# A change to a kernel

A Trainium2 kernel in Tile for eight cores. Each change is traced through the code before it is run; then its result is given, and at the end why.

## The inputs

From the reference program:

~~~python
kernel_name = 'mk_adaln_d1_jaxref_r4_0a29e5'
_drawn_inputs = setup_float32
def setup_float32(seed: int=0):
    np.random.seed(seed)
    _w = jnp.asarray
    def _L0_attn_setup():
        import jax, jax.numpy as jnp
        import numpy as np
        B, C, L = (64, 128, 1024)
        key = jax.random.key(0)
        x = jax.random.normal(key, (B, C, L), dtype=jnp.float32)
        return {'x': x}
    _L0_attn_in = _L0_attn_setup()
    def _L0_ffn_setup():
        import jax, jax.numpy as jnp
        import numpy as np
        D_MODEL = 1024
        D_FF = 2752
        key = jax.random.key(0)
        k1, k2, k3, k4 = jax.random.split(key, 4)
        x = jax.random.normal(k1, (2, 512, D_MODEL), dtype=jnp.float32)
        W_gate = jax.random.normal(k2, (D_FF, D_MODEL), dtype=jnp.float32) * D_MODEL ** (-0.5)
        W_up = jax.random.normal(k3, (D_FF, D_MODEL), dtype=jnp.float32) * D_MODEL ** (-0.5)
        W_down = jax.random.normal(k4, (D_MODEL, D_FF), dtype=jnp.float32) * D_FF ** (-0.5)
        return {'x': x, 'W_gate': W_gate, 'W_up': W_up, 'W_down': W_down}
    _L0_ffn_in = _L0_ffn_setup()
    _L0_c = _w((lambda *s: np.random.randn(*s).astype(np.float32) * 0.05)(2, 1024))
    _L0_wmod = _w((lambda *s: np.random.randn(*s).astype(np.float32) * 0.05)(1024, 6 * 1024) * 1024 ** (-0.5))
    _d = {'L0_attn_x': _L0_attn_in['x'], 'L0_ffn_W_gate': _L0_ffn_in['W_gate'], 'L0_ffn_W_up': _L0_ffn_in['W_up'], 'L0_ffn_W_down': _L0_ffn_in['W_down'], 'L0_c': _L0_c, 'L0_wmod': _L0_wmod}
    _x0 = _d['L0_attn_x']
    _d['L0_attn_x'] = jax.random.normal(jax.random.fold_in(jax.random.key(0), 1), (2, 2048, 1024), dtype=_x0.dtype)
    del _x0
    return _d
def setup_float32(seed=0):
    import zlib
    import numpy as np
    out = dict(_drawn_inputs(seed))
    spreads = {}
    factors = {}
    for name, (base, spread) in spreads.items():
        noise = np.random.default_rng([zlib.crc32(name.encode()), seed]).standard_normal(out[name].shape)
        drawn = base * np.exp(spread * noise) if base else spread * noise
        out[name] = jnp.asarray(drawn.astype(out[name].dtype))
    for name, factor in factors.items():
        out[name] = (out[name] * factor).astype(out[name].dtype)
    return out
def setup_inputs():
    return {k: jnp.asarray(v).astype(jnp.bfloat16) for k, v in setup_float32(0).items()}
~~~

## The kernel

This version passes the check below. Lines that stand in the diff are not repeated here, as marked.

~~~python
import numpy as np
import concourse.bass as bass
import concourse.tile as tile
from concourse import mybir
from concourse.masks import make_identity
ALL = ("core_a", "core_b", "hbm")
BF = mybir.dt.bfloat16
F32 = mybir.dt.float32
ACTF = mybir.ActivationFunctionType
ALU = mybir.AluOpType
GROUPS = [list(range(8))]
NB = 8
NJ = 21
LEFT = 64
CHUNKS = [[0, 1, 2, 3, 4], [5, 6, 7, 8, 9], [10, 11, 12, 13, 14], [15, 16, 17, 18, 19, 20, 21]]
WDCH = [list(range(0, 11)), list(range(11, 22))]
def input_shard_spec():
    return {
        "L0_attn_x": (None, ALL, None),
# ... lines 20 to 26 stand in the diff
    x_d = ins["L0_attn_x"]
    wg_d = ins["L0_ffn_W_gate"]
    wu_d = ins["L0_ffn_W_up"]
    wd_d = ins["L0_ffn_W_down"]
# ... lines 31 to 38 stand in the diff
    with big as big, per as per, wrk as wrk, tc.tile_pool(name="drp", bufs=1, space=bass.MemoryType.DRAM) as drp:
        A0 = 0
        B0 = 45056
        C0 = B0 + 47104
        D0 = C0 + 22528
        def tl(pool, shape, dt, name, **k):
# ... lines 45 to 118 stand in the diff
            qaa = tl(big, [128, 2, 1024], BF, "qaa", offset=C0)
            qab = tl(big, [128, 2, 1024], BF, "qab", offset=C0 + 4096)
            qbb = tl(big, [128, 2, 1024], BF, "qbb", offset=C0 + 8192)
# ... lines 122 to 151 stand in the diff
                for j in CHUNKS[i]:
                    for w_sb in (wg_sb, wu_sb):
                        if j < NJ:
                            blocks.append((off, 128, w_sb[:, j * 128:(j + 1) * 128], ident[:]))
                            off += 128
                        else:
                            blocks.append((off, LEFT, w_sb[0:LEFT, NJ * 128:NJ * 128 + 128], ident[0:LEFT, 0:LEFT]))
# ... lines 159 to 165 stand in the diff
                    e = grp[-1][0] + grp[-1][1]
                    evac(stage[i][:, o0:e], pt[:, 0:e - o0])
            def transpose_wd(i):
# ... lines 169 to 175 stand in the diff
                            nc.tensor.transpose(pt[:, k, :], src, ident[:])
                        else:
                            nc.tensor.transpose(pt[0:LEFT, k, :], wd_sb[:, NJ * 128:2752], ident[:])
                    full = [j for j in grp if j < NJ]
                    evac(stage_d[i][:, g:g + len(full), :], pt[:, 0:len(full), :])
                    if len(full) < len(grp):
# ... lines 182 to 191 stand in the diff
                with tc.collective(replica_groups=GROUPS, shared_outs=[wgu[i][:] for i in idx], sems=len(idx), stream="w") as cc:
                    incs = []
                    for s, i in zip(cc.sems, idx):
# ... lines 195 to 275 stand in the diff
            T1 = tl(per, [128, 3, 8], F32, "T1")
            nc.vector.tensor_tensor(S3[:], Q[:, 0:3, :], K1[:], op=ALU.mult)
            nc.vector.tensor_tensor(S3[:], S3[:], K4[:], op=ALU.add)
            for q, K in ((3, K2), (4, K3)):
                nc.vector.tensor_tensor(T1[:], K[:], Q[:, q:q + 1, :].to_broadcast([128, 3, 8]), op=ALU.mult)
                nc.vector.tensor_tensor(S3[:], S3[:], T1[:], op=ALU.add)
            M = tl(per, [128, 2, 8], F32, "M")
            E = tl(per, [128, 2, 2, 8], F32, "E")
            nc.vector.tensor_tensor(M[:], S3[:, 0:2, :], S3[:, 1:3, :], op=ALU.max)
            nc.vector.tensor_tensor(E[:, 0], S3[:, 0:2, :], M[:], op=ALU.subtract)
            nc.vector.tensor_tensor(E[:, 1], S3[:, 1:3, :], M[:], op=ALU.subtract)
            nc.scalar.activation(E[:], E[:], ACTF.Exp, scale=float(2048.0 ** -0.5))
            nc.vector.tensor_tensor(M[:], E[:, 0], E[:, 1], op=ALU.add)
            nc.vector.reciprocal(M[:], M[:])
            nc.vector.tensor_tensor(M[:], M[:], g1[:], op=ALU.mult)
            kap = tl(per, [128, 2, 8], F32, "kap")
# ... lines 292 to 315 stand in the diff
                nc.vector.tensor_tensor(w[:], x1T[:, blk, :], mean[:], op=ALU.subtract)
# ... lines 317 to 325 stand in the diff
                for i, ch in enumerate(CHUNKS):
                    if j in ch:
                        return wgu[i], (j - ch[0]) * 256
            j = 0
            first = 3
            groups = [list(range(first))] + [[j] for j in range(first, NJ)]
            for grp in groups:
                pg = {}
                for j in grp:
                    pg[j] = (tl(ps, [128, 512], F32, "pg", tag="mm", bufs=6), tl(ps, [128, 512], F32, "pu", tag="mm", bufs=6))
                for r in range(NB):
                    for j in grp:
                        wt, o = wcol(j)
                        nc.tensor.matmul(pg[j][0][:], wt[:, r, o:o + 128], h2[:, r, :], start=(r == 0), stop=(r == 7))
                        nc.tensor.matmul(pg[j][1][:], wt[:, r, o + 128:o + 256], h2[:, r, :], start=(r == 0), stop=(r == 7))
                for j in grp:
                    sg = tl(wrk, [128, 512], BF, "sg", tag="t512", bufs=5)
                    nc.scalar.activation(sg[:], pg[j][0][:], ACTF.Silu)
                    nc.vector.tensor_tensor(actv[:, j, :], pg[j][1][:], sg[:], op=ALU.mult)
            wt, o = wcol(21)
            pl = tl(ps, [128, 512], F32, "pl", tag="mm", bufs=6)
            for r in range(NB):
                nc.tensor.matmul(pl[:], wt[:, r, o:o + 128], h2[:, r, :], start=(r == 0), stop=(r == 7))
            sg = tl(wrk, [128, 512], BF, "sg", tag="t512", bufs=5)
            up = tl(wrk, [64, 512], BF, "up", tag="up", bufs=1)
            nc.scalar.activation(sg[0:64, :], pl[0:64, :], ACTF.Silu)
            nc.scalar.copy(up[:], pl[64:128, :])
            nc.vector.tensor_tensor(actv[0:64, 21, :], up[:], sg[0:64, :], op=ALU.mult)
            wd = [tl(big, [128, 8, 11, 128], BF, f"wd{i}", offset=A0 + 22528 * i) for i in range(2)]
            with tc.collective(replica_groups=GROUPS, shared_outs=[wd[0][:], wd[1][:]], sems=2, stream="w") as cc:
                incs = []
                for i in range(2):
                    incs.append(cc.remote_dma_broadcast_einops(
                        wd[i][:].rearrange("p r a b -> p r (a b)"), stage_d[i][:].rearrange("p a b -> p (a b)"),
                        remote_sem=cc.sems[i], repeat="R p f -> S p R f"))
                for i in range(2):
                    cc.wait_inc(cc.sems[i], incs[i], acquire=[wd[i][:]])
            x1k = tl(big, [128, 4, 1024], BF, "x1k", offset=D0)
            for t in range(4):
                pt = tl(ps, [128, 1024], BF, "ptx", tag="tr", bufs=2)
                for blk in range(NB):
                    nc.tensor.transpose(pt[:, blk * 128:(blk + 1) * 128], x1T[:, blk, t * 128:(t + 1) * 128], ident[:])
                nc.vector.tensor_copy(x1k[:, t, :], pt[:])
            gb = tl(per, [128, 2, 1024], F32, "gb")
# ... lines 370 to 376 stand in the diff
            nc.vector.tensor_copy(g2r[:], pgt[:])
            gbd = drp.tile([2, 1024], F32, name="gbd")
            nc.sync.dma_start(gbd[:].rearrange("b (k p) -> (b k) p", p=128), g2r[:])
            for b in range(2):
                nc.sync.dma_start(gb[:, b, :], gbd[b:b + 1, :].to_broadcast([128, 1024]))
            for t in range(4):
                b = t // 2
                ob = tl(wrk, [128, 1024], BF, "ob", tag="ob", bufs=2)
                for h in range(2):
                    po = tl(ps, [128, 512], F32, "po", tag="mm", bufs=6)
                    for j in range(22):
                        kk = 128 if j < NJ else LEFT
                        nc.tensor.matmul(po[:], actv[0:kk, j, t * 128:(t + 1) * 128],
                                         wd[j // 11][0:kk, 4 * h:4 * h + 4, j % 11, :], start=(j == 0), stop=(j == 21))
                    tmp = tl(wrk, [128, 512], BF, "tmp", tag="t512", bufs=5)
                    nc.vector.tensor_tensor(tmp[:], po[:], gb[:, b, 512 * h:512 * (h + 1)], op=ALU.mult)
                    nc.vector.tensor_tensor(ob[:, 512 * h:512 * (h + 1)], tmp[:], x1k[:, t, 512 * h:512 * (h + 1)], op=ALU.add)
                rec = tl(big, [128, 8, 1024], BF, f"rec{t}", offset=B0 + 16384 * (t % 2))
                with tc.collective(replica_groups=GROUPS, shared_outs=[rec[:]], sems=1, stream="o") as cc:
                    inc = cc.remote_dma_broadcast_einops(rec[:], ob[:], remote_sem=cc.sems[0], repeat="R p f -> S p R f")
                    cc.wait_inc(cc.sems[0], inc, acquire=[rec[:]])
                nc.sync.dma_start(
                    out[b].rearrange("(r t p) d -> t p r d", r=8, t=2)[t % 2], rec[:])
~~~

## The check

Each version is built for the chip and then run in the instruction-level simulator with its race detector on. The run must end, and the outputs must be finite and agree with the reference within bounds. A version can fail by a data race, a semaphore race, a deadlock, NaN or inf, wrong values, a read of memory that it has not written, or a refusal by the build. The simulator fills memory that was never written with NaN and refuses most reads of bytes that still belong to an earlier tile. Tile gives a tile its slot at its first write; tiles of one tag take their slots in the order in which the code first writes them, while other ready work may be reordered; a deadlock over slots is found when the kernel is built.

## Change 1, to the kernel above

~~~diff
--- before.py
+++ after.py
@@ -20,7 +20,6 @@
         "L0_ffn_W_gate": (None, ALL),
         "L0_ffn_W_up": (None, ALL),
         "L0_ffn_W_down": (ALL, None),
-        "L0_wmod": (None, ALL),
     }
 def kernel(tc, ins, outs):
     nc = tc.nc
@@ -31,8 +30,8 @@
     c_d = ins["L0_c"]
     wm_d = ins["L0_wmod"]
     out = outs[0]
-    sel_d = nc.inline_tensor(np.tile(np.eye(5, dtype=np.float32), (8, 1)), name="sel_tab")
-    id16_d = nc.inline_tensor(np.kron(np.eye(8), np.tile(np.eye(2), (2, 1))).astype(np.float32), name="id16_tab")
+    sel_d = nc.inline_tensor(np.tile(np.eye(4, dtype=np.float32), (8, 1)), name="sel_tab")
+    hl_d = nc.inline_tensor(np.kron(np.eye(8), np.tile(np.eye(2), (2, 1))).astype(np.float32), name="hl_tab")
     big = tc.tile_pool(name="big", bufs=1)
     per = tc.tile_pool(name="per", bufs=1)
     wrk = tc.tile_pool(name="wrk", bufs=3)
@@ -45,74 +44,87 @@
             return pool.tile(shape, dt, name=name, **k)
         ch_cols = [sum(256 if j < NJ else 128 for j in ch) for ch in CHUNKS]
         ch_off = [A0, A0 + 20480, B0, B0 + 20480]
+        nc.scalar.preload_act_table_set("natural_log_exp_and_others")
         c_sb = tl(per, [16, 128], BF, "c_sb")
         nc.scalar.dma_start(c_sb[:], c_d[:, :].rearrange("b (k p) -> (b k) p", p=128))
+        sel = tl(per, [32, 4], F32, "sel")
+        hl = tl(per, [32, 16], F32, "hl")
+        nc.scalar.dma_start(sel[:], sel_d[:, :])
+        nc.scalar.dma_start(hl[:], hl_d[:, :])
+        pid = nc.sync.partition_id()
         xs = tl(big, [128, 4, 1024], BF, "xs", offset=B0)
-        for b in range(2):
-            for t in range(2):
-                nc.sync.dma_start(xs[:, b * 2 + t, :], x_d[b, t * 128:(t + 1) * 128, :])
-        wm = tl(big, [128, 8, 768], BF, "wm", offset=B0 + 8192)
-        for h in range(2):
-            nc.scalar.dma_start(
-                wm[:, 4 * h:4 * h + 4, :],
-                wm_d[512 * h:512 * (h + 1), :].rearrange("(k p) c -> p k c", p=128))
-        sel = tl(per, [40, 5], F32, "sel")
-        id16 = tl(per, [32, 16], F32, "id16")
-        nc.scalar.dma_start(sel[:], sel_d[:, :])
-        nc.scalar.dma_start(id16[:], id16_d[:, :])
-        ident = tl(per, [128, 128], BF, "ident")
-        make_identity(nc, ident[:])
-        oh = tl(per, [128, 5, 5], BF, "oh")
-        nc.vector.memset(oh[:], 0.0)
-        for q in range(5):
-            nc.vector.memset(oh[:, q, q:q + 1], 1.0)
-        ones = tl(per, [128, 128], BF, "ones")
-        nc.vector.memset(ones[:], 1.0 / 1024.0)
+        xorder = [0, 2, 1, 3]
+        for i in xorder:
+            nc.sync.dma_start(xs[:, i, :], x_d[i // 2, (i % 2) * 128:(i % 2 + 1) * 128, :])
+        wm = [tl(big, [128, 8, 384], BF, f"wm{h}", offset=B0 + 8192 + 6144 * h) for h in range(2)]
+        def load_wm(h):
+            for u in range(2):
+                nc.sync.dma_start(
+                    wm[h][:, 4 * u:4 * u + 4, :],
+                    wm_d[512 * u:512 * (u + 1), bass.ds(pid * 384 + 3072 * h, 384)].rearrange("(k p) c -> p k c", p=128))
         wg_sb = tl(big, [128, NJ * 128 + 128], BF, "wg_sb", offset=D0)
         wu_sb = tl(big, [128, NJ * 128 + 128], BF, "wu_sb", offset=D0 + 5632)
         wd_sb = tl(per, [128, 2752], BF, "wd_sb")
+        def load_gu(j0, j1):
+            for w_sb, w_d in ((wg_sb, wg_d), (wu_sb, wu_d)):
+                v = w_d[0:NJ * 128, :].rearrange("(p j) d -> p j d", j=NJ)
+                nc.sync.dma_start(w_sb[:, j0 * 128:j1 * 128].rearrange("p (j d) -> p j d", d=128), v[:, j0:j1, :])
+        load_wm(0)
+        load_gu(0, 5)
+        load_wm(1)
+        load_gu(5, NJ)
         for w_sb, w_d in ((wg_sb, wg_d), (wu_sb, wu_d)):
-            nc.sync.dma_start(
-                w_sb[:, 0:NJ * 128],
-                w_d[0:NJ * 128, :].rearrange("(p j) d -> p (j d)", j=NJ))
             nc.sync.dma_start(w_sb[0:LEFT, NJ * 128:NJ * 128 + 128], w_d[NJ * 128:2752, :])
         nc.sync.dma_start(wd_sb[:], wd_d[:, :])
+        ident = tl(per, [128, 128], BF, "ident")
+        make_identity(nc, ident[:])
+        oh = tl(per, [128, 32], BF, "oh")
+        nc.vector.memset(oh[:], 0.0)
+        nc.vector.memset(oh[:, 0:1], 1.0)
+        ones = tl(per, [128, 128], BF, "ones")
+        nc.vector.memset(ones[:], 1.0 / 1024.0)
+        epst = tl(per, [128, 1], F32, "epst")
+        nc.vector.memset(epst[:], 1e-5)
+        stage = [tl(per, [128, ch_cols[i]], BF, f"stage{i}") for i in range(4)]
+        stage_d = [tl(per, [128, 11, 128], BF, f"stage_d{i}") for i in range(2)]
         psA = tc.tile_pool(name="psA", bufs=1, space=bass.MemoryType.PSUM)
         with psA as ps:
-            th = tl(per, [16, 128], F32, "th")
-            nc.scalar.activation(th[:], c_sb[:], ACTF.Exp, scale=-1.0)
+            def trt(shape, dt, name):
+                return tl(ps, shape, dt, name, tag="tr", bufs=2)
+            def rowt(name):
+                return tl(ps, [128, 512], F32, name, tag="row", bufs=2)
+            ps_c = trt([128, 16], BF, "ps_c")
+            nc.tensor.transpose(ps_c[:], c_sb[:], ident[0:16, 0:16])
+            cT = tl(per, [128, 16], F32, "cT")
+            th = tl(per, [128, 16], F32, "th")
+            scT = tl(per, [128, 2, 16], BF, "scT")
+            nc.vector.tensor_copy(cT[:], ps_c[:])
+            nc.scalar.activation(th[:], cT[:], ACTF.Exp, scale=-1.0)
             nc.vector.tensor_scalar(th[:], th[:], 1.0, None, op0=ALU.add)
             nc.vector.reciprocal(th[:], th[:])
-            nc.vector.tensor_tensor(th[:], th[:], c_sb[:], op=ALU.mult)
-            sc = tl(per, [16, 2, 128], BF, "sc")
-            nc.vector.tensor_copy(sc[:, 0, :], th[:])
-            nc.vector.tensor_tensor(sc[:, 1, :], th[:], sc[:, 0, :], op=ALU.subtract)
-            ps_sc = tl(ps, [128, 2, 16], BF, "ps_sc", tag="tr", bufs=2)
-            for u in range(2):
-                nc.tensor.transpose(ps_sc[:, u, :], sc[:, u, :], ident[0:16, 0:16])
-            scT = tl(per, [128, 4, 8], BF, "scT")
-            nc.vector.tensor_copy(scT[:].rearrange("p b k -> p (b k)"), ps_sc[:].rearrange("p b k -> p (b k)"))
-            ps_mod = tl(ps, [4, 1024], F32, "ps_mod", tag="row", bufs=1)
-            for k in range(8):
-                nc.tensor.matmul(ps_mod[:, 0:512], scT[:, :, k], wm[:, k, 0:512], start=(k == 0), stop=(k == 7))
-                nc.tensor.matmul(ps_mod[:, 512:768], scT[:, :, k], wm[:, k, 512:768], start=(k == 0), stop=(k == 7))
-            modrow = tl(per, [4, 768], F32, "modrow")
-            nc.scalar.copy(modrow[:], ps_mod[:, 0:768])
-            modG = tl(per, [32, 768], F32, "modG")
-            with tc.collective(replica_groups=GROUPS, shared_outs=[modG[:]], sems=1, stream="mod") as cc:
-                inc = cc.remote_dma_broadcast_einops(modG[:], modrow[:], remote_sem=cc.sems[0], repeat="R b f -> S (R b) f")
-                cc.wait_inc(cc.sems[0], inc, acquire=[modG[:]])
+            nc.vector.tensor_tensor(th[:], th[:], cT[:], op=ALU.mult)
+            nc.vector.tensor_copy(scT[:, 0, :], th[:])
+            nc.vector.tensor_tensor(scT[:, 1, :], th[:], scT[:, 0, :], op=ALU.subtract)
+            scv = scT[:].rearrange("p u (b k) -> p (u b) k", k=8)
             z = tl(big, [128, 4, 1024], BF, "z", offset=B0 + 20480)
-            epst = tl(per, [128, 1], F32, "epst")
-            nc.vector.memset(epst[:], 1e-5)
             mv = tl(per, [128, 4, 2], F32, "mv")
             rs = tl(per, [128, 4], F32, "rs")
-            for i in range(4):
-                st = tl(wrk, [128, 2, 6], F32, "st", tag="st")
-                for h in range(2):
-                    nc.vector.bn_stats(st[:, h, :], xs[:, i, 512 * h:512 * (h + 1)])
-                nc.vector.bn_aggr(mv[:, i, :], st[:].rearrange("p a b -> p (a b)"))
-                nc.scalar.activation(rs[:, i:i + 1], mv[:, i, 1:2], ACTF.Ln, bias=epst[:])
+            junk = tl(big, [128, 1024], BF, "junk", offset=C0 + 20480)
+            nm = tl(per, [128, 2], F32, "nm")
+            for n, i in enumerate(xorder):
+                if n == 2:
+                    nc.scalar.activation(junk[:], xs[:, i, :], ACTF.Copy, accum_out=nm[:, 0:1])
+                    nc.vector.tensor_scalar(mv[:, i, 0:1], nm[:, 0:1], 1.0 / 1024.0, None, op0=ALU.mult)
+                    nc.vector.tensor_scalar(nm[:, 1:2], nm[:, 0:1], -1.0 / 1024.0, None, op0=ALU.mult)
+                    nc.scalar.activation(junk[:], xs[:, i, :], ACTF.Square, bias=nm[:, 1:2], accum_out=mv[:, i, 1:2])
+                    sc = 1.0 / 1024.0
+                else:
+                    st = tl(wrk, [128, 2, 6], F32, "st", tag="st")
+                    for h in range(2):
+                        nc.vector.bn_stats(st[:, h, :], xs[:, i, 512 * h:512 * (h + 1)])
+                    nc.vector.bn_aggr(mv[:, i, :], st[:].rearrange("p a b -> p (a b)"))
+                    sc = 1.0
+                nc.scalar.activation(rs[:, i:i + 1], mv[:, i, 1:2], ACTF.Ln, bias=epst[:], scale=sc)
                 nc.scalar.activation(rs[:, i:i + 1], rs[:, i:i + 1], ACTF.Exp, scale=-0.5)
                 nc.vector.tensor_scalar(z[:, i, :], xs[:, i, :], mv[:, i, 0:1], rs[:, i:i + 1],
                                         op0=ALU.subtract, op1=ALU.mult)
@@ -122,30 +134,123 @@
             for t in range(2):
                 nc.scalar.activation(qaa[:, t, :], z[:, t, :], ACTF.Square)
                 nc.vector.tensor_tensor(qab[:, t, :], z[:, t, :], z[:, 2 + t, :], op=ALU.mult)
-                nc.scalar.activation(qbb[:, t, :], z[:, 2 + t, :], ACTF.Square)
-            ps_st = tl(ps, [5, 1024], F32, "ps_st", tag="row", bufs=1)
-            for h in range(2):
-                n = 0
-                for t in range(2):
-                    for q, src in ((3, z[:, t, :]), (0, qaa[:, t, :]), (4, z[:, 2 + t, :]), (1, qab[:, t, :]), (2, qbb[:, t, :])):
-                        nc.tensor.matmul(ps_st[:, 512 * h:512 * (h + 1)], oh[:, q, :], src[:, 512 * h:512 * (h + 1)],
-                                         start=(n == 0), stop=(n == 9))
-                        n += 1
-            strow = tl(per, [5, 1024], F32, "strow")
-            nc.scalar.copy(strow[:], ps_st[:])
-            stG = tl(per, [40, 1024], F32, "stG")
+                if t == 0:
+                    nc.scalar.activation(qbb[:, t, :], z[:, 2 + t, :], ACTF.Square)
+                else:
+                    nc.vector.tensor_tensor(qbb[:, t, :], z[:, 2 + t, :], z[:, 2 + t, :], op=ALU.mult)
+            SA, CA, GA = range(3)
+            def mod_rows(h):
+                pm = rowt(f"pm{h}")
+                for k in range(8):
+                    nc.tensor.matmul(pm[0:4, 0:384], scv[:, :, k], wm[h][:, k, :], start=(k == 0), stop=(k == 7))
+                row = tl(per, [4, 384], F32, f"modrow{h}")
+                nc.scalar.copy(row[:], pm[0:4, 0:384])
+                G = tl(per, [32, 384], F32, f"modG{h}")
+                with tc.collective(replica_groups=GROUPS, shared_outs=[G[:]], sems=1, stream=f"mod{h}") as cc:
+                    inc = cc.remote_dma_broadcast_einops(G[:], row[:], remote_sem=cc.sems[0], repeat="R b f -> S (R b) f")
+                    cc.wait_inc(cc.sems[0], inc, acquire=[G[:]])
+                return G
+            def mod_cols(h, G):
+                pc = trt([128, 3, 16], F32, f"pc{h}")
+                for j in range(3):
+                    nc.tensor.matmul(pc[:, j, :], G[:, j * 128:(j + 1) * 128], hl[:], start=True, stop=True)
+                m = tl(per, [128, 2, 3, 8], F32, f"mod{h}")
+                for b in range(2):
+                    nc.vector.tensor_copy(
+                        m[:, b].rearrange("p c k -> p (c k)").rearrange("p (r j) -> p r j", j=3),
+                        pc[:].rearrange("p j (r b) -> p b r j", b=2)[:, b])
+                return m
+            G0 = mod_rows(0)
+            sp = [rowt("sp0"), rowt("sp1"), trt([128, 512], F32, "sp2")]
+            for t in range(2):
+                for g, src in ((3, z[:, t, :]), (4, z[:, 2 + t, :]), (1, qab[:, t, :]), (0, qaa[:, t, :]), (2, qbb[:, t, :])):
+                    for h in range(2):
+                        dst = sp[h][32 * g:32 * g + 32, :] if g < 4 else sp[2][32 * h:32 * h + 32, :]
+                        nc.tensor.matmul(dst, oh[:], src[:, 512 * h:512 * (h + 1)], start=(t == 0), stop=(t == 1),
+                                         tile_position=(0, 32 * (g if g < 4 else h)))
+            strow = tl(per, [128, 1536], F32, "strow")
+            nc.gpsimd.memset(strow[64:128, 1024:1536], 0.0)
+            nc.scalar.copy(strow[:, 0:512], sp[0][:])
+            nc.vector.tensor_copy(strow[:, 512:1024], sp[1][:])
+            nc.scalar.copy(strow[0:64, 1024:1536], sp[2][0:64, :])
+            stG = tl(per, [32, 1536], F32, "stG")
             with tc.collective(replica_groups=GROUPS, shared_outs=[stG[:]], sems=1, stream="stat") as cc:
-                inc = cc.remote_dma_broadcast_einops(stG[:], strow[:], remote_sem=cc.sems[0], repeat="R q f -> S (R q) f")
+                inc = cc.remote_dma_broadcast_einops(stG[:], strow[0:128:32, :], remote_sem=cc.sems[0], repeat="R q f -> S (R q) f")
                 cc.wait_inc(cc.sems[0], inc, acquire=[stG[:]])
-            stage = [tl(per, [128, ch_cols[i]], BF, f"stage{i}") for i in range(4)]
-            stage_d = [tl(per, [128, 11, 128], BF, f"stage_d{i}") for i in range(2)]
+            mod = mod_cols(0, G0)
+            def clamp(dst, src, shape):
+                m = tl(wrk, shape, F32, "cl_m", tag="cl_m")
+                s = tl(wrk, shape, F32, "cl_s", tag="cl_s")
+                nc.vector.scalar_tensor_tensor(m[:], src, -1.0, src, op0=ALU.mult, op1=ALU.max)
+                nc.vector.tensor_scalar(m[:], m[:], 0.25, None, op0=ALU.max)
+                nc.vector.tensor_scalar(s[:], src, 0.0, 2.0, op0=ALU.is_ge, op1=ALU.mult)
+                nc.vector.scalar_tensor_tensor(dst, s[:], -1.0, m[:], op0=ALU.add, op1=ALU.mult)
+            A1 = tl(per, [128, 2, 8], F32, "A1")
+            nc.vector.tensor_scalar(A1[:], mod[:, :, CA, :], 1.0, None, op0=ALU.add)
+            hT = tl(big, [128, NB, 512], BF, "hT", offset=B0 + 28672)
+            Dt = tl(big, [128, NB, 256], BF, "Dt", offset=C0 + 12288)
+            for blk in range(0, NB, 2):
+                pt = trt([128, 2, 512], BF, "ptz")
+                for u in range(2):
+                    for i in range(4):
+                        nc.tensor.transpose(pt[:, u, i * 128:(i + 1) * 128], z[:, i, (blk + u) * 128:(blk + u + 1) * 128], ident[:])
+                for u in range(2):
+                    k = blk + u
+                    nc.scalar.activation(hT[:, k, 0:256], pt[:, u, 0:256], ACTF.Identity,
+                                         bias=mod[:, 0, SA, k:k + 1], scale=A1[:, 0, k:k + 1])
+                    nc.vector.tensor_scalar(hT[:, k, 256:512], pt[:, u, 256:512], A1[:, 1, k:k + 1], mod[:, 1, SA, k:k + 1],
+                                            op0=ALU.mult, op1=ALU.add)
+                    nc.gpsimd.tensor_tensor(Dt[:, k, :], hT[:, k, 256:512], hT[:, k, 0:256], op=ALU.subtract)
+            g1 = tl(per, [128, 2, 8], F32, "g1")
+            clamp(g1[:], mod[:, :, GA, :], [128, 2, 8])
+            gg = tl(per, [128, 2, 8], F32, "gg")
+            nc.vector.tensor_scalar(gg[:], g1[:], 2.0, None, op0=ALU.mult)
+            dg = tl(per, [128, 2, NB, 128], BF, "dg")
+            for k in range(NB):
+                for b in range(2):
+                    nc.vector.tensor_scalar(dg[:, b, k, :], ident[:], gg[:, b, k:k + 1], None, op0=ALU.mult)
+            K1 = tl(per, [128, 3, 8], F32, "K1")
+            K2 = tl(per, [128, 3, 8], F32, "K2")
+            K3 = tl(per, [128, 3, 8], F32, "K3")
+            K4 = tl(per, [128, 3, 8], F32, "K4")
+            Aa, Ab, sa_, sb_ = A1[:, 0, :], A1[:, 1, :], mod[:, 0, SA, :], mod[:, 1, SA, :]
+            nc.gpsimd.memset(K2[:, 2, :], 0.0)
+            nc.gpsimd.memset(K3[:, 0, :], 0.0)
+            V = nc.vector
+            V.tensor_tensor(K1[:, 0, :], Aa, Aa, op=ALU.mult)
+            V.tensor_tensor(K1[:, 1, :], Aa, Ab, op=ALU.mult)
+            V.tensor_tensor(K1[:, 2, :], Ab, Ab, op=ALU.mult)
+            V.scalar_tensor_tensor(K2[:, 0, :], Aa, 2.0, sa_, op0=ALU.mult, op1=ALU.mult)
+            V.tensor_tensor(K2[:, 1, :], Aa, sb_, op=ALU.mult)
+            V.tensor_tensor(K3[:, 1, :], Ab, sa_, op=ALU.mult)
+            V.scalar_tensor_tensor(K3[:, 2, :], Ab, 2.0, sb_, op0=ALU.mult, op1=ALU.mult)
+            V.scalar_tensor_tensor(K4[:, 0, :], sa_, 2048.0, sa_, op0=ALU.mult, op1=ALU.mult)
+            V.scalar_tensor_tensor(K4[:, 1, :], sa_, 2048.0, sb_, op0=ALU.mult, op1=ALU.mult)
+            V.scalar_tensor_tensor(K4[:, 2, :], sb_, 2048.0, sb_, op0=ALU.mult, op1=ALU.mult)
+            NP = 4
+            base = tl(per, [128, NB - NP, 512], BF, "base")
+            xb = []
+            def base_block(k, last):
+                p = tl(ps, [128, 512], F32, f"xb{k}", tag="xb", bufs=NP)
+                for i in range(4):
+                    nc.tensor.matmul(p[:, i * 128:(i + 1) * 128], xs[:, i, k * 128:(k + 1) * 128], ident[:], start=True, stop=False,
+                                     skip_group_check=True)
+                for b in range(2):
+                    nc.tensor.matmul(p[:, 256 * b:256 * (b + 1)], dg[:, b, k, :], hT[:, k, 256 * b:256 * (b + 1)], start=False, stop=last,
+                                     skip_group_check=True)
+                return p
+            for k in range(NP, NB):
+                p = base_block(k, True)
+                nc.scalar.copy(base[:, k - NP, :], p[:])
+            for k in range(NP):
+                xb.append(base_block(k, False))
             nev = [0]
             def evac(dst, src):
                 nev[0] += 1
                 if nev[0] % 2:
+                    nc.scalar.copy(dst, src)
+                else:
                     nc.vector.tensor_copy(dst, src)
-                else:
-                    nc.scalar.copy(dst, src)
             def transpose_chunk(i):
                 blocks = []
                 off = 0
@@ -159,7 +264,7 @@
                             off += LEFT
                 while blocks:
                     grp, blocks = blocks[:7], blocks[7:]
-                    pt = tl(ps, [128, 1024], BF, "pt", tag="tr", bufs=2)
+                    pt = trt([128, 1024], BF, "ptw")
                     o0 = grp[0][0]
                     for (o, n, src, idn) in grp:
                         nc.tensor.transpose(pt[:, o - o0:o - o0 + n], src, idn)
@@ -169,7 +274,7 @@
                 js = WDCH[i]
                 for g in range(0, 11, 6):
                     grp = js[g:g + 6]
-                    pt = tl(ps, [128, 8, 128], BF, "pt", tag="tr", bufs=2)
+                    pt = trt([128, 8, 128], BF, "ptd")
                     for k, j in enumerate(grp):
                         if j < NJ:
                             src = wd_sb[:, 0:NJ * 128].rearrange("p (q j) -> p j q", j=NJ)[:, j, :]
@@ -182,10 +287,6 @@
                         nc.vector.memset(stage_d[i][:, g + len(full), :], 0.0)
                         nc.vector.tensor_copy(stage_d[i][0:LEFT, g + len(full), :], pt[0:LEFT, len(full), :])
             wgu = [None] * 4
-            for i in range(4):
-                transpose_chunk(i)
-            for i in range(2):
-                transpose_wd(i)
             def send_chunks(idx):
                 for i in idx:
                     wgu[i] = tl(big, [128, 8, ch_cols[i]], BF, f"wgu{i}", offset=ch_off[i])
@@ -195,81 +296,15 @@
                         incs.append(cc.remote_dma_broadcast_einops(wgu[i][:], stage[i][:], remote_sem=s, repeat="R p f -> S p R f"))
                     for s, i, inc in zip(cc.sems, idx, incs):
                         cc.wait_inc(s, inc, acquire=[wgu[i][:]])
+            transpose_chunk(0)
+            transpose_chunk(1)
             send_chunks([0, 1])
-            xT = tl(big, [128, NB, 512], BF, "xT", offset=B0 + 28672)
-            zT = tl(big, [128, NB, 512], BF, "zT", offset=B0 + 36864)
-            for (dst, src) in ((xT, xs), (zT, z)):
-                for blk in range(0, NB, 2):
-                    pt = tl(ps, [128, 2, 512], BF, "pt2", tag="tr", bufs=2)
-                    for u in range(2):
-                        for i in range(4):
-                            nc.tensor.transpose(pt[:, u, i * 128:(i + 1) * 128], src[:, i, (blk + u) * 128:(blk + u + 1) * 128], ident[:])
-                    evac(dst[:, blk:blk + 2, :], pt[:])
-            ps_mc = tl(ps, [128, 6, 16], F32, "ps_mc", tag="col", bufs=1)
-            for j in range(6):
-                nc.tensor.matmul(ps_mc[:, j, :], modG[:, j * 128:(j + 1) * 128], id16[:], start=True, stop=True)
-            mod = tl(per, [128, 2, 6, 8], F32, "mod")
-            for b in range(2):
-                nc.vector.tensor_copy(
-                    mod[:, b].rearrange("p c k -> p (c k)").rearrange("p (r j) -> p r j", j=6),
-                    ps_mc[:].rearrange("p j (r b) -> p b r j", b=2)[:, b])
-            SA, CA, GA, SB, CB, GB = range(6)
-            def clamp(dst, src, shape):
-                m = tl(wrk, shape, F32, "cl_m", tag="cl_m")
-                s = tl(wrk, shape, F32, "cl_s", tag="cl_s")
-                nc.vector.scalar_tensor_tensor(m[:], src, -1.0, src, op0=ALU.mult, op1=ALU.max)
-                nc.vector.tensor_scalar(m[:], m[:], 0.25, None, op0=ALU.max)
-                nc.vector.tensor_scalar(s[:], src, 0.0, 2.0, op0=ALU.is_ge, op1=ALU.mult)
-                nc.vector.scalar_tensor_tensor(dst, s[:], -1.0, m[:], op0=ALU.add, op1=ALU.mult)
-            A1 = tl(per, [128, 2, 8], F32, "A1")
-            nc.vector.tensor_scalar(A1[:], mod[:, :, CA, :], 1.0, None, op0=ALU.add)
-            A2 = tl(per, [128, 2, 8], F32, "A2")
-            nc.vector.tensor_scalar(A2[:], mod[:, :, CB, :], 1.0, None, op0=ALU.add)
-            g1 = tl(per, [128, 2, 8], F32, "g1")
-            clamp(g1[:], mod[:, :, GA, :], [128, 2, 8])
-            S1 = mod[:, :, SA, :]
-            al = tl(per, [128, 2, 8], F32, "al")
-            ga2 = tl(per, [128, 2, 8], F32, "ga2")
-            nc.vector.scalar_tensor_tensor(al[:], g1[:], 2.0, A1[:], op0=ALU.mult, op1=ALU.mult)
-            nc.vector.scalar_tensor_tensor(ga2[:], g1[:], 2.0, S1, op0=ALU.mult, op1=ALU.mult)
-            nA = tl(per, [128, 8], F32, "nA")
-            nc.vector.tensor_scalar(nA[:], A1[:, 0, :], -1.0, None, op0=ALU.mult)
-            ds = tl(per, [128, 8], F32, "ds")
-            nc.vector.tensor_tensor(ds[:], mod[:, 1, SA, :], mod[:, 0, SA, :], op=ALU.subtract)
-            K1 = tl(per, [128, 3, 8], F32, "K1")
-            K2 = tl(per, [128, 3, 8], F32, "K2")
-            K3 = tl(per, [128, 3, 8], F32, "K3")
-            K4 = tl(per, [128, 3, 8], F32, "K4")
-            Aa, Ab, sa_, sb_ = A1[:, 0, :], A1[:, 1, :], mod[:, 0, SA, :], mod[:, 1, SA, :]
-            V = nc.gpsimd
-            V.memset(K2[:, 2, :], 0.0)
-            V.memset(K3[:, 0, :], 0.0)
-            V.tensor_tensor(K1[:, 0, :], Aa, Aa, op=ALU.mult)
-            V.tensor_tensor(K1[:, 1, :], Aa, Ab, op=ALU.mult)
-            V.tensor_tensor(K1[:, 2, :], Ab, Ab, op=ALU.mult)
-            nc.vector.scalar_tensor_tensor(K2[:, 0, :], Aa, 2.0, sa_, op0=ALU.mult, op1=ALU.mult)
-            V.tensor_tensor(K2[:, 1, :], Aa, sb_, op=ALU.mult)
-            V.tensor_tensor(K3[:, 1, :], Ab, sa_, op=ALU.mult)
-            nc.vector.scalar_tensor_tensor(K3[:, 2, :], Ab, 2.0, sb_, op0=ALU.mult, op1=ALU.mult)
-            nc.vector.scalar_tensor_tensor(K4[:, 0, :], sa_, 2048.0, sa_, op0=ALU.mult, op1=ALU.mult)
-            nc.vector.scalar_tensor_tensor(K4[:, 1, :], sa_, 2048.0, sb_, op0=ALU.mult, op1=ALU.mult)
-            nc.vector.scalar_tensor_tensor(K4[:, 2, :], sb_, 2048.0, sb_, op0=ALU.mult, op1=ALU.mult)
-            base = tl(big, [128, NB, 512], BF, "base", offset=C0 + 12288)
-            Dt = tl(big, [128, NB, 256], BF, "Dt", offset=B0)
+            G1 = mod_rows(1)
+            ps_q = trt([128, 5, 8], F32, "ps_q")
             for blk in range(NB):
-                u = tl(wrk, [128, 512], BF, "u", tag="t512", bufs=5)
-                for b in range(2):
-                    nc.scalar.activation(u[:, 256 * b:256 * (b + 1)], zT[:, blk, 256 * b:256 * (b + 1)], ACTF.Identity,
-                                         bias=ga2[:, b, blk:blk + 1], scale=al[:, b, blk:blk + 1])
-                nc.vector.tensor_tensor(base[:, blk, :], u[:], xT[:, blk, :], op=ALU.add)
-                v = tl(wrk, [128, 256], BF, "v", tag="v")
-                nc.vector.tensor_scalar(v[:], zT[:, blk, 256:512], A1[:, 1, blk:blk + 1], ds[:, blk:blk + 1],
-                                        op0=ALU.mult, op1=ALU.add)
-                nc.vector.scalar_tensor_tensor(Dt[:, blk, :], zT[:, blk, 0:256], nA[:, blk:blk + 1], v[:],
-                                               op0=ALU.mult, op1=ALU.add)
-            ps_q = tl(ps, [128, 5, 8], F32, "ps_q", tag="col", bufs=1)
-            for blk in range(NB):
-                nc.tensor.matmul(ps_q[:, :, blk], stG[:, blk * 128:(blk + 1) * 128], sel[:], start=True, stop=True)
+                nc.tensor.matmul(ps_q[:, 0:4, blk], stG[:, blk * 128:(blk + 1) * 128], sel[:], start=True, stop=True)
+            for u in range(4):
+                nc.tensor.matmul(ps_q[:, 4, u:8:4], stG[:, 1024 + u * 128:1024 + (u + 1) * 128], sel[:, 0:2], start=True, stop=True)
             Q = tl(per, [128, 5, 8], F32, "Q")
             nc.vector.tensor_copy(Q[:], ps_q[:])
             S3 = tl(per, [128, 3, 8], F32, "S3")
@@ -292,24 +327,41 @@
             nc.vector.tensor_tensor(kap[:, 0, :], E[:, 1, 0, :], M[:, 0, :], op=ALU.mult)
             nc.vector.scalar_tensor_tensor(kap[:, 1, :], E[:, 0, 1, :], -1.0, M[:, 1, :], op0=ALU.mult, op1=ALU.mult)
             x1T = tl(per, [128, NB, 512], BF, "x1T")
-            ps_m = tl(ps, [128, 512], F32, "ps_m", tag="lnm", bufs=1)
-            ps_v = tl(ps, [128, 512], F32, "ps_v", tag="lnv", bufs=1)
-            for blk in range(NB):
-                for b in range(2):
-                    nc.vector.scalar_tensor_tensor(x1T[:, blk, 256 * b:256 * (b + 1)], Dt[:, blk, :], kap[:, b, blk:blk + 1],
-                                                   base[:, blk, 256 * b:256 * (b + 1)], op0=ALU.mult, op1=ALU.add)
+            ps_m = rowt("ps_m")
+            ps_v = rowt("ps_v")
+            dk = tl(per, [128, 2, NP, 128], BF, "dk")
+            for n, k in enumerate([0, 4, 1, 5, 2, 6, 3, 7]):
                 sq = tl(wrk, [128, 512], BF, "sq", tag="sq", bufs=2)
-                nc.scalar.activation(sq[:], x1T[:, blk, :], ACTF.Square)
-                nc.tensor.matmul(ps_m[:], ones[:], x1T[:, blk, :], start=(blk == 0), stop=(blk == NB - 1))
-                nc.tensor.matmul(ps_v[:], ones[:], sq[:], start=(blk == 0), stop=(blk == NB - 1))
+                if k < NP:
+                    for b in range(2):
+                        if b == 0:
+                            nc.vector.tensor_scalar(dk[:, b, k, :], ident[:], kap[:, b, k:k + 1], None, op0=ALU.mult)
+                        else:
+                            nc.scalar.mul(dk[:, b, k, :], ident[:], kap[:, b, k:k + 1])
+                        nc.tensor.matmul(xb[k][:, 256 * b:256 * (b + 1)], dk[:, b, k, :], Dt[:, k, :], start=False, stop=True,
+                                         skip_group_check=True)
+                    nc.scalar.copy(x1T[:, k, :], xb[k][:])
+                    nc.vector.tensor_tensor(sq[:], x1T[:, k, :], x1T[:, k, :], op=ALU.mult)
+                else:
+                    for b in range(2):
+                        nc.vector.scalar_tensor_tensor(x1T[:, k, 256 * b:256 * (b + 1)], Dt[:, k, :], kap[:, b, k:k + 1],
+                                                       base[:, k - NP, 256 * b:256 * (b + 1)], op0=ALU.mult, op1=ALU.add)
+                    nc.scalar.activation(sq[:], x1T[:, k, :], ACTF.Square)
+                nc.tensor.matmul(ps_m[:], ones[:], x1T[:, k, :], start=(n == 0), stop=(n == NB - 1))
+                nc.tensor.matmul(ps_v[:], ones[:], sq[:], start=(n == 0), stop=(n == NB - 1))
             mean = tl(per, [128, 512], BF, "mean")
             msq = tl(per, [128, 512], F32, "msq")
             rst = tl(per, [128, 512], BF, "rst")
             nc.scalar.activation(msq[:], ps_m[:], ACTF.Square)
-            nc.scalar.copy(mean[:], ps_m[:])
+            nc.vector.tensor_copy(mean[:], ps_m[:])
             nc.vector.tensor_tensor(msq[:], ps_v[:], msq[:], op=ALU.subtract)
             nc.scalar.activation(msq[:], msq[:], ACTF.Ln, bias=epst[:])
             nc.scalar.activation(rst[:], msq[:], ACTF.Exp, scale=-0.5)
+            nc.scalar.preload_act_table_set("silu_and_others")
+            mod2 = mod_cols(1, G1)
+            SB, CB, GB = range(3)
+            A2 = tl(per, [128, 2, 8], F32, "A2")
+            nc.vector.tensor_scalar(A2[:], mod2[:, :, CB, :], 1.0, None, op0=ALU.add)
             h2 = tl(per, [128, NB, 512], BF, "h2")
             for blk in range(NB):
                 w = tl(wrk, [128, 512], BF, "w", tag="t512", bufs=5)
@@ -317,9 +369,13 @@
                 nc.vector.tensor_tensor(w[:], w[:], rst[:], op=ALU.mult)
                 for b in range(2):
                     nc.vector.tensor_scalar(h2[:, blk, 256 * b:256 * (b + 1)], w[:, 256 * b:256 * (b + 1)],
-                                            A2[:, b, blk:blk + 1], mod[:, b, SB, blk:blk + 1], op0=ALU.mult, op1=ALU.add)
+                                            A2[:, b, blk:blk + 1], mod2[:, b, SB, blk:blk + 1], op0=ALU.mult, op1=ALU.add)
+            for i in (2, 3):
+                transpose_chunk(i)
+            for i in range(2):
+                transpose_wd(i)
             send_chunks([2, 3])
-        psB = tc.tile_pool(name="psB", bufs=1, space=bass.MemoryType.PSUM)
+        psB = tc.tile_pool(name="psB", bufs=1, space=bass.MemoryType.PSUM, reuse_waits="tile")
         with psB as ps:
             actv = tl(big, [128, 22, 512], BF, "actv", offset=C0)
             def wcol(j):
@@ -370,7 +426,7 @@
             idf = tl(big, [128, 128], F32, "idf", offset=D0 + 8192)
             make_identity(nc, idf[:])
             g2 = tl(per, [128, 2, 8], F32, "g2")
-            clamp(g2[:], mod[:, :, GB, :], [128, 2, 8])
+            clamp(g2[:], mod2[:, :, GB, :], [128, 2, 8])
             pgt = tl(ps, [16, 128], F32, "pgt", tag="tr", bufs=2)
             nc.tensor.matmul(pgt[:], g2[:].rearrange("p b k -> p (b k)"), idf[:], start=True, stop=True)
             g2r = tl(per, [16, 128], F32, "g2r")
~~~

### Trace

1. Hunks in order.
- The shard spec drops `L0_wmod`. `sel_tab` becomes eye(4) tiled to [32,4], and `hl_tab` [32,16] replaces `id16_tab`.
- Loads: `wm` splits into two [128,8,384] tiles read at `pid * 384 + 3072 * h`; the weight loads are cut and reordered.
- Modulation: `c` is transposed first. `mod_rows` and `mod_cols` run per half, with streams `mod0` and `mod1`.
- Layer norm: the third visited tile uses `accum_out`, with `junk` at C0+20480.
- Statistics: `oh` is [128,32], outputs go to column tiles, `strow` is [128,1536] and `stG` is [32,1536].
- `hT` comes directly from `ptz`, and `Dt` from `hT`.
- `base_block` builds the residual in PSUM (tag `xb`, 4 buffers), with a later `dk` matmul for blocks 0..3.
- Weight transposes and sends are reordered. `mod2` feeds the second norm and `g2`. Pool `psB` gains `reuse_waits="tile"`.

2. PSUM space in `psA`: `tr` 2, `row` 2, `xb` 4, each tile at most 2 KiB. That is 8 banks of 8.

3. Tag order for `row`: pm0, sp0, sp1, pm1, ps_m, ps_v. sp1 needs the slot of pm0, freed by `nc.scalar.copy(row[:], pm[0:4, 0:384])`, which precedes it in the code. pm1 needs the slot of sp0 or sp1, whose last readers are the strow copies. For `tr`, sp2 is written before pc0 and released by the copy to `strow[0:64, 1024:1536]`. The four `xb` tiles of k=4..7 are released by `nc.scalar.copy(base[:, k - NP, :], p[:])`; the four of k=0..3 then stay open until `x1T`. No other tile takes that tag, so no slot cycle appears.

4. Modulation indices: `scv` merges u (stride 16) and b (stride 8) into four columns at stride 8: hi b0, hi b1, lo b0, lo b1. Gathered row r*4+(u b) meets `hl`, whose entry is 1 at column r*2+b, so hi and lo are summed. Core r holds columns 384r..384r+383 of a half, so chunk 3r+j equals c*8+k, as the rearrange with `j=3` expects. Core 0 starts at column 0; core 7, h=1 ends at 2688+3072+384 = 6144, the full width. `L0_c` is also absent from the printed spec and read whole, which matches reading `L0_wmod` whole. The last b slice of `mod2` uses indices 0..2, matching `range(3)`.

5. Statistics: `oh` has ones only in column 0, so a matmul puts its sum on the first row of its quadrant and zeros on the other 31. Group g<4 writes quadrant g of sp0 and sp1; g=4 writes quadrant h of sp2. Does `start=(t == 0)` of one group clear another? The PSUM page of the Trainium skill makes the cleared region bank × written quadrants, and these quadrants differ. The t=1 matmuls therefore add.

The send takes partitions 0, 32, 64 and 96. All 1536 columns there are written: sp0, sp1, then sp2 on 0..63 and the gpsimd zeros on 64..127. `sel[:, 0:2]` picks rows q=0 and q=1 into `u:8:4`, that is blocks u and u+4. The numbers fit.

6. Norm tile n=2 is i=1. `accum_out` gives the sum, nm[:,1] is minus the mean, and Square accumulates the centred sum of squares. `scale=1/1024` then yields the variance, with `epst` already set. `junk` occupies C0+20480..22528, clear of the q tiles and of `Dt` (C0+12288..16384).

7. SBUF space. The big pool ends at D0+11264 = 125952 bytes. In `per`, the sum comes to about 82944: stages 11008, stage_d 5632, wd_sb 5504, strow and stG 12288, modrow and modG 6144, dg 4096, base 4096, dk 2048, x1T, h2 and gb 24576, and the remaining small tiles. `wrk` is about 12864. The total is about 221760 of 229376 physical bytes. The earlier kernel, by the same count, is about 209952.

The total lies above 212992, which is what remains if a 16 KiB descriptor scratch is kept. That scratch serves DMAs issued from GpSimd; the printed lines show no plain DMA there, but the queue of the remote broadcasts is not visible. A refusal is possible and not settled by the printed lines.

8. Residual blocks. The lines are
`nc.tensor.matmul(p[:, i * 128:(i + 1) * 128], xs[:, i, k * 128:(k + 1) * 128], ident[:], start=True, stop=False,`
and then, for b,
`nc.tensor.matmul(p[:, 256 * b:256 * (b + 1)], dg[:, b, k, :], hT[...], start=False, stop=last,`.
Do the four starts disturb each other? `p` is [128,512] F32, exactly one bank, and each matmul writes all four quadrants.

The PSUM page states that a starting matmul clears the bits of the whole 2 KiB bank on the quadrants it writes, leaving the data. By hand for k=4:
- i=0 writes columns 0..127, with bits set there.
- i=1 clears the bank, then sets 128..255. Columns 0..127 keep x but have clear bits.
- i=2 clears again and leaves 256..383 set.
- i=3 leaves only 384..511 set.

Matmuls into one bank of one tile stay in program order on TensorE, so no schedule changes this for the four starts as written.

9. Next, b=0 with `start=False` covers columns 0..255, where every bit is clear: it overwrites, and x is lost there. b=1 covers 256..511: columns 256..383 are overwritten, and only 384..511 add onto x. `skip_group_check=True` appears on these calls and can only silence a check; it changes no bit. If another order of the i matmuls were chosen, three of four column groups would still lose x.

For k=4..7 the damaged tile goes to `base`. For k=0..3 the `dk` matmul with `start=False` then adds correctly, because the bits are now set, but x is already missing. So `x1T` holds 2*g1*h plus the attention difference without x on 384 of 512 tokens, in all eight blocks.

10. Does anything restore x later? `x1T` feeds `ps_m`, `ps_v`, `h2` and `x1k`. No later line reads `xs`. x is a unit normal draw, and the clamp keeps |g1| at 0.25 or a little above, so the missing term is of order 1 in the output. All bytes are written and finite, so no NaN follows.

11. Remaining places. `K2[:, 2, :]` and `K3[:, 0, :]` are zeroed by gpsimd before the S3 loop. `dg` and `dk` have per-partition scalars from `gg` and `kap`, written earlier. The gpsimd `Dt` subtraction reads only SBUF. The late `transpose_chunk(2)` and `transpose_chunk(3)` read `wg_sb` and `wu_sb` before `x1k` takes D0. `wgu[2]` and `wgu[3]` land on B0, where xs, wm, z and hT are finished in code order; the other cores' share of that ordering rests on the collective, whose insides are not printed.

12. Weighing: the only fault certain from the printed lines is the cleared written-bits in `base_block`, which drops the residual on three quarters of the tokens. A space refusal would be met earlier but hangs on an unseen scratch reservation. The forecast is a run that ends with finite outputs far from the reference.

Verdict before the run: it gives wrong values (chance of passing: 22 in 100).

### Result

The version was refused by the build.

~~~text
ValueError: Not enough space for pool "wrk" with 12.5625 kb per partition, max_allocated=0 in MemoryType.SB. There was 3.84375 kb per partition left
Pool allocated at kernel.py:46
~~~

## Trying a fix

Step 7 foresaw this refusal: "wrk" asks 12864 bytes and 3936 remain, 8928 short. A repair must take that from `per`; `dg`, `base` and `dk` (10240) fit idle bytes of `big`. Steps 8 and 9's bank-clearing starts in `base_block` would surface next, so only `i == 0` may start.

~~~diff
--- before.py
+++ after.py
@@ -206,5 +206,5 @@
             gg = tl(per, [128, 2, 8], F32, "gg")
             nc.vector.tensor_scalar(gg[:], g1[:], 2.0, None, op0=ALU.mult)
-            dg = tl(per, [128, 2, NB, 128], BF, "dg")
+            dg = tl(big, [128, 2, NB, 128], BF, "dg", offset=B0 + 36864)
             for k in range(NB):
                 for b in range(2):
@@ -229,10 +229,10 @@
             V.scalar_tensor_tensor(K4[:, 2, :], sb_, 2048.0, sb_, op0=ALU.mult, op1=ALU.mult)
             NP = 4
-            base = tl(per, [128, NB - NP, 512], BF, "base")
+            base = tl(big, [128, NB - NP, 512], BF, "base", offset=C0 + 16384)
             xb = []
             def base_block(k, last):
                 p = tl(ps, [128, 512], F32, f"xb{k}", tag="xb", bufs=NP)
                 for i in range(4):
-                    nc.tensor.matmul(p[:, i * 128:(i + 1) * 128], xs[:, i, k * 128:(k + 1) * 128], ident[:], start=True, stop=False,
+                    nc.tensor.matmul(p[:, i * 128:(i + 1) * 128], xs[:, i, k * 128:(k + 1) * 128], ident[:], start=(i == 0), stop=False,
                                      skip_group_check=True)
                 for b in range(2):
@@ -330,5 +330,5 @@
             ps_m = rowt("ps_m")
             ps_v = rowt("ps_v")
-            dk = tl(per, [128, 2, NP, 128], BF, "dk")
+            dk = tl(big, [128, 2, NP, 128], BF, "dk", offset=A0 + 40960)
             for n, k in enumerate([0, 4, 1, 5, 2, 6, 3, 7]):
                 sq = tl(wrk, [128, 512], BF, "sq", tag="sq", bufs=2)
~~~

Freeing 10240 bytes against a shortage of 8928 leaves 1312. The chosen bytes are idle: `dg` lies behind `hT`, `base` between `Dt` and `junk`, `dk` behind `wgu[1]`. Their later owners `wgu[3]`, `actv` and `wd[1]` are written after the last reads, in code order. One start per bank clears the bits once, so x survives and the later products add. Remaining risks are collective ordering or a build refusal hidden until now. Chance of passing: 77 in 100.

The patched version passed the check.

The run confirms that the space now suffices and that the patched version passes; it was not run on a chip. The patch cures the refusal and keeps all of the change. The `start=(i == 0)` hunk was never tested alone, so it rests on the PSUM rule. "A repair must take that from `per`" is too strong: `wrk` could also shrink. `strow` at B0 + 36864 with `base` at C0 + 16384 would free as much.

## Why change 1 failed

The deciding rule is the Trainium skill's SBUF size: 224 KiB active per partition, about 208 KiB usable on trn2 after the descriptor scratch. The message bears it out: with 125952 bytes in `big` and about 82944 in `per`, a limit of 212992 leaves about 4096, close to the 3936 reported, where 229376 would leave about 20480. Before the change the kernel came to about 209952 bytes by step 7's count, below that limit. Its `base` lay in `big` at C0 + 12288, and it had neither `dg` nor `dk`.

On a chip. The build refuses this version, so no program exists and nothing reaches a chip.

The trace in hindsight. Step 7 went wrong at its close. It formed the total 221760, put it above 212992, and then left it open because the scratch "serves DMAs issued from GpSimd". That made the reservation depend on the issuing queue. The build kept the scratch out of the space for tiles, so the total was already a refusal, 8768 bytes over by that count and 8928 by the message. The comparison with 229376 was the wrong limit.

Step 12 repeats the error. It rightly says that a refusal would be met earlier, but it still calls the reservation unseen and so forecasts a run that ends.

Steps 8 and 9 named a second fault in `base_block`. No run carried it past the build, so no result shows its effect; it follows from the PSUM page. In the patched version `start=(i == 0)` clears once, the matmuls for i=1 to 3 find clear bits and overwrite, and the `dg` matmuls then find set bits and add onto x.

To carry over. When a change adds or enlarges SBUF tiles in a nearly full kernel, add every pool open at the same time in bytes, few-partition tiles at full cost, and compare with the 208 KiB usable on trn2. A total above it is a build refusal and ranks before any fault of the run.
